# A change to a kernel

A Trainium2 kernel in raw Bass. Each change is traced through the code before it is run; then its result is given, and at the end why.

## The inputs

From the reference program:

~~~python
kernel_name = 'mk_prb_d4_jaxref_r8_775e81'
~~~

The reference program's inputs, by name, type and shape:

~~~text
L0_attn_inputs: float32 [16, 256, 128]
L0_attn_W_in: float32 [128, 512]
L0_attn_K_conv: float32 [4, 1, 256]
L0_attn_b_conv: float32 [256]
L0_attn_W_x: float32 [128, 96]
L0_attn_W_dt: float32 [64, 256]
L0_attn_b_dt: float32 [256]
L0_attn_A_log: float32 [256, 16]
L0_attn_D: float32 [256]
L0_attn_W_out: float32 [256, 128]
L0_attn_b_out: float32 [128]
L0_ffn_norm_weight: float32 [128]
L0_ffn_router_weight: float32 [16, 128]
L0_ffn_router_bias: float32 [16]
L0_ffn_fc1_weight: float32 [12, 512, 128]
L0_ffn_fc1_bias: float32 [12, 512]
L0_ffn_fc2_weight: float32 [12, 128, 512]
L0_ffn_fc2_bias: float32 [12, 128]
L0_ffn_constant_vectors: float32 [2, 128]
L1_attn_Wq: float32 [128, 128]
L1_attn_bq: float32 [128]
L1_attn_Wk: float32 [128, 128]
L1_attn_bk: float32 [128]
L1_attn_Wv: float32 [128, 128]
L1_attn_bv: float32 [128]
L1_attn_Wo: float32 [128, 128]
L1_attn_bo: float32 [128]
L1_ffn_w1: float32 [8, 352, 128]
L1_ffn_w2: float32 [8, 128, 352]
L1_ffn_w3: float32 [8, 352, 128]
L1_ffn_new_w1: float32 [1, 352, 128]
L1_ffn_new_w2: float32 [1, 128, 352]
L1_ffn_new_w3: float32 [1, 352, 128]
L1_ffn_gate_weight: float32 [8, 128]
L1_ffn_new_gate_weight: float32 [1, 128]
L1_ffn_gate_bias: float32 [1]
L2_attn_w_qkv: float32 [128, 384]
L2_attn_b_qkv: float32 [384]
L2_attn_a_q: float32 [8, 16]
L2_attn_b_q: float32 [16, 8]
L2_attn_a_v: float32 [8, 16]
L2_attn_b_v: float32 [16, 8]
L2_attn_w_proj: float32 [128, 128]
L2_attn_b_proj: float32 [128]
L2_ffn_ln_g: float32 [128]
L2_ffn_ln_b: float32 [128]
L2_ffn_attn_w: float32 [128, 128]
L2_ffn_attn_b: float32 [128]
L2_ffn_gate_w: float32 [128, 8]
L2_ffn_w1: float32 [8, 128, 512]
L2_ffn_b1: float32 [8, 512]
L2_ffn_w2: float32 [8, 512, 128]
L2_ffn_b2: float32 [8, 128]
L2_ffn_next_w: float32 [128, 128]
L2_ffn_next_b: float32 [128]
L3_attn_ln_g: float32 [128]
L3_attn_ln_b: float32 [128]
L3_attn_W_in: float32 [128, 640]
L3_attn_b_in: float32 [640]
L3_attn_W_out: float32 [256, 128]
L3_attn_b_out: float32 [128]
L3_attn_gamma_q: float32 [128]
L3_attn_beta_q: float32 [128]
L3_attn_gamma_k: float32 [128]
L3_attn_beta_k: float32 [128]
L3_ffn_wg: float32 [128, 8]
L3_ffn_w1: float32 [8, 128, 512]
L3_ffn_b1: float32 [8, 512]
L3_ffn_w2: float32 [8, 512, 128]
L3_ffn_b2: float32 [8, 128]
~~~

## The kernel

This version passes the check below. Parts that the changes do not touch are left out, as marked.

~~~python
from collections import namedtuple
from contextlib import ExitStack, contextmanager
import concourse.bass as bass
from concourse import mybir
F32 = mybir.dt.float32
BF16 = mybir.dt.bfloat16
I32 = mybir.dt.int32
ALU = mybir.AluOpType
ACT = mybir.ActivationFunctionType
AX_X = mybir.AxisListType.X
P = 128
D = 128
BATCH, T = 16, 256
N = BATCH * T
NT = N // P
# ... lines 16 to 20 left out
ROW, ID, WEIGHT, BLANKS = D + 2, D, D + 1, 4
# ... lines 22 to 47 left out
def section(nc, title, *names):
    sems = [nc.alloc_semaphore(f"{title}_{n}") for n in names]
    with ExitStack() as ctx:
        def sb(name, shape, dt=F32):
            return ctx.enter_context(nc.sbuf_tensor(f"{title}_{name}", shape, dt))
        yield namedtuple("Section", names + ("sems", "sb"))(*sems, sems, sb)
    nc.clear_and_free_semaphores(sems)
# ... lines 55 to 57 left out
def setup(nc, g, t, x_in):
    with section(nc, "setup", "filled", "consts") as s, nc.Block() as block:
# ... lines 60 to 66 left out
        def _(pool):
# ... lines 68 to 73 left out
            nc.gpsimd.iota(g.blank[:, :, ID].bitcast(I32), pattern=[[0, BLANKS]], base=2 * N, channel_multiplier=0,
                           allow_small_or_imprecise_dtypes=True).then_inc(s.consts, 1)
            for b in (g.ident, g.ident_b):
                nc.gpsimd.affine_select(out=b[:], in_=b[:], compare_op=ALU.not_equal, fill=1.0, base=0,
                                        pattern=[[-1, P]], channel_multiplier=1).then_inc(s.consts, 1)
            nc.gpsimd.affine_select(out=g.before[:], in_=g.before[:], compare_op=ALU.is_ge, fill=1.0, base=0,
                                    pattern=[[-1, P]], channel_multiplier=1).then_inc(s.consts, 1)
            pool.wait_ge(s.consts, 4)
def mark_rows(nc, g, marked, k, w):
    nc.gpsimd.iota(g.xn_row[:, :, ID].bitcast(I32), pattern=[[P, NT]], base=k * N, channel_multiplier=1,
                   allow_small_or_imprecise_dtypes=True).then_inc(marked, 1)
    nc.gpsimd.tensor_copy(g.xn_row[:, :, WEIGHT], w).then_inc(marked, 1)
def normalise(nc, g, title, src, dst, dst_t, scale_col=None, bias_col=None, pool_job=None,
              router=None, n_exp=0, disp=None, arriving=(), router_scale=None, prefetch=None, second=None, raw=False,
              table=None, beside=None):
    G = 4
    LB = 7
    RAW_ROOTS = 2
    with section(nc, title, "cols_in", "stats_done", "aggr_done", "var_ready", "std_ready", "rstd_step", "xn_ready",
# ... lines 93 to 115 left out
        with nc.Block() as block:
            @block.sync
            def _(sp):
# ... lines 119 to 134 left out
                if disp is not None and disp.shape[1] == ROW:
                    view = disp.rearrange("(p r) d -> p r d", p=P)
                    n = view.shape[1] // BLANKS * BLANKS
                    sp.dma_start(view[:, 0:n].rearrange("p (a b) d -> p a (b d)", b=BLANKS), rows(g.blank[:])[
                        :, None, :].to_broadcast([P, n // BLANKS, BLANKS * ROW])).then_inc(s.zeroed, 16)
                    if n < view.shape[1]:
                        blanks = 2
                        sp.dma_start(view[:, n:].rearrange("p a d -> p (a d)"), rows(g.blank[:, 0:view.shape[1] - n])
                                     ).then_inc(s.zeroed, 16)
                elif disp is not None:
                    rep = disp.shape[0] * D // P // 512
                    sp.dma_start(disp.rearrange("(p r) d -> p (r d)", p=P).rearrange("p (r c) -> p r c", c=512),
                                 g.zeros[:, None, :].to_broadcast([P, rep, 512])).then_inc(s.zeroed, 16)
                if job:
                    job.later_loads(sp)
                if disp is not None:
# ... lines 151 to 247 left out
            def _(act):
# ... lines 249 to 262 left out
                for b in range(NT // G):
# ... lines 264 to 267 left out
                    to = dst_t[:, b * G * P:(b + 1) * G * P]
                    if scale_col is not None:
                        nc.scalar.activation(to, g.ps[:, b % LB, :], ACT.Identity, scale=cols[:, 0:1],
                                             bias=cols[:, 1:2]).then_inc(s.t_ready, 1)
                    else:
                        nc.scalar.copy(to, g.ps[:, b % LB, :]).then_inc(s.t_ready, 1)
# ... lines 274 to 300 left out
    second_root(nc, dve, step, root, var, std, inv, r2)
def mamba_front(nc, g, t, u, gate_d, delta, bc_d, r, disp, ybuf, scattered, f):
    SHIFTS = ((1, 0), (0, -1), (2, 1), (3, 2))
    AT_COUNT, AT_SIGMOID = 3, 3
    CH = 512
    NCH = N // CH
# ... lines 307 to 317 stand in the diff
        b_dt = s.sb("b_dt", [P, DC])
        dtx = s.sb("dtx", [P, 2, CH])
        bc = s.sb("bc", [W, 2, CH])
        with ExitStack() as early:
            job = routing(nc, g, s, lambda name, shape, dt=F32: early.enter_context(
                nc.sbuf_tensor(f"route0_{name}", shape, dt)), t, "route0", E0, 2, CAP0, FIRST_MLP0, r, banks=(4, 5),
# ... lines 324 to 334 left out
        def cols(ch):
            return slice(ch * CH, (ch + 1) * CH)
        with nc.Block() as block:
            @block.sync
            def _(sp):
                for dst, src in ((w_dt_in, "m_w_dt_in"), (w_bc, "m_w_bc"), (w_dt, "m_w_dt"), (b_dt, "m_b_dt")):
                    sp.dma_start(dst[:], t[src]).then_inc(s.delta_in, 16)
                sp.dma_start(b_out[:], t["m_b_out"].to_broadcast([P, D])).then_inc(s.b_out_in, 16)
                for dst, src in ((f.a_neg, "m_a_log"), (f.d_col, "m_d"), (f.w_out, "m_w_out")):
                    sp.dma_start(dst[:], t[src]).then_inc(f.scan_in, 16)
                sp.dma_start(consts[:], t["f0_const"].to_broadcast([P, 2, D])).then_inc(s.b_out_in, 16)
                for k in range(2):
                    sp.dma_start(ybuf[k * N:(k + 1) * N, :].rearrange("(t p) d -> p t d", p=P),
                                 g.xn[:]).then_inc(s.rows_set, 16)
                def store_rows(ch):
                    sp.wait_ge(s.bc_done, ch + 1)
                    sp.dma_start(bc_d[0, :, cols(ch)], bc[:, ch % 2]).then_inc(bc_out[ch % 2], 16)
                for b in range(BATCH):
# ... lines 353 to 358 left out
                for p in range(2):
                    sp.wait_ge(gate_out[p], BATCH // 2 * 16)
                    sp.wait_ge(bc_out[p], NCH // 2 * 16)
                sp.wait_ge(s.rows_set, 32)
            @block.gpsimd
            def _(pool):
                job.gpsimd(pool)
# ... lines 366 to 379 stand in the diff
                    x = g.xn_t[:, cols(ch)]
                    if ch == 0:
                        pe.wait_ge(s.delta_in, 64)
                    elif ch == BESIDE + 1:
                        pe.wait_ge(s.act_done, BATCH)
                    else:
                        pe.wait_ge(s.dtx_done, before(ch) + 1)
                        pe.wait_ge(s.bc_done, before(ch) + 1)
                    nc.tensor.matmul(g.ps[:, dt_bank(ch), :], w_dt_in[:], x, start=True, stop=True)
                    nc.tensor.matmul(g.ps[0:W, bc_bank(ch), :], w_bc[:], x, start=True,
                                     stop=True).then_inc(s.dt_ready, 1)
                def steps(ch):
                    pe.wait_ge(s.dtx_done, ch + 1)
                    if ch == 0:
                        pe.wait_ge(s.r_done, 1)
                    elif ch != BESIDE + 1:
                        pe.wait_ge(s.zb_done, before(ch) + 1)
# ... lines 397 to 399 left out
                    ins.then_inc(s.z_ready, 1)
                for b in range(BATCH):
# ... lines 402 to 408 left out
                    if b >= 2:
                        pe.wait_ge(s.act_done, b - 1)
# ... lines 411 to 428 left out
            def _(act):
                def absolute(ch):
                    act.wait_ge(s.zb_done, ch + 1)
# ... lines 432 to 441 left out
                for b in range(BATCH):
# ... lines 443 to 454 left out
                    ins.then_inc(s.act_done, 1)
# ... lines 456 to 472 left out
            def _(dve):
                def take(ch):
                    dve.wait_ge(s.dt_ready, ch + 1)
                    if ch >= 2:
                        dve.wait_ge(s.z_ready, ch - 1)
                        dve.wait_ge(bc_out[ch % 2], ch // 2 * 16)
                    nc.vector.tensor_copy(dtx[:, ch % 2], g.ps[:, dt_bank(ch), :]).then_inc(s.dtx_done, 1)
                    nc.vector.tensor_copy(bc[:, ch % 2], g.ps[0:W, bc_bank(ch), :]).then_inc(s.bc_done, 1)
                def give(ch):
                    dve.wait_ge(s.z_ready, ch + 1)
                    for c in range(DC):
                        ins = nc.vector.tensor_scalar(delta[:, c, cols(ch)], g.ps[:, z_bank(ch) + c, :], b_dt[:, c:c + 1],
                                                      None, ALU.add)
                    ins.then_inc(s.zb_done, 1)
                def finish(ch):
                    dve.wait_ge(s.ln_done, ch + 1)
# ... lines 489 to 510 stand in the diff
                take(BESIDE)
                take(BESIDE + 1)
                give(BESIDE)
                give(BESIDE + 1)
                take(BESIDE + 2)
# ... lines 516 to 523 left out
def mamba_scan(nc, g, t, u, gate_d, delta, bc_d, disp, ybuf, r, scattered, f):
# ... lines 525 to 528 left out
    DA, E0_BANK, BO, E1_BANK = 0, 4, 5, 7
    Y_BANK = (3, 6)
    PIECES = TT // P
    RING, HELD, AHEAD, HELD_X = 3, 4, 6, 4
    NE, CT = E0 - FIRST_MLP0, CAP0 // P
    W2, B1, B2, WN = FC * P, 2 * FC * P, 2 * FC * P + FC, 2 * FC * P + FC + D
    FIRST, SPACING = NT - SCATTERED_IN_FRONT + 3, 6
    TURN, UP0, UP1, DOWN0, DOWN1 = 0, 2, 4, 6, 7
    A_TURN, A_UP0, A_UP1 = 2, 4, 6
    GRP, SLOTS = 4, 4
    NGRP = NT // GRP
    RESULT = DOWN1 + 5
    Q_LOAD = FIRST + SPACING * (NE - 1) + RESULT + 4
    Q_WEIGH, EACH = Q_LOAD + 2, 3
    JOINED = NB - 2
    names = [f"rows_in{j}" for j in range(NGRP)]
    with section(nc, "scan", *names, "skip_made", "zeroed", "du_ready", "bu_made",
                 "da_ready", "scan_done", "hc_ready", "sum_done", "yg_ready", "o_ready", "o_taken",
                 "gate_in", "b_in0", "b_in1", "b_in2", "b_in3", "c_in0", "c_in1", "c_in2", "c_in3", "ew_in0", "ew_in1", "ex_in0", "ex_in1", "ex_in2", "ex_in3", "turned", "xt_ready", "h_ready",
                 "act_done", "y_ready", "y_out", "stored", "weighted", "joined", "x_taken") as s:
        a_neg, d_col, w_out = f.a_neg, f.d_col, f.w_out
        d_diag = s.sb("d_diag", [P, DC, P])
        exp_centre = s.sb("exp_centre", [P, 1])
        du = s.sb("du", [P, 2, DC, TT])
        b_rows = s.sb("b_rows", [P, HELD, TT])
        c_rows = s.sb("c_rows", [P, HELD, TT])
        hc = s.sb("hc", [P, RING, TT])
        yg = s.sb("yg", [P, DC, TT])
        gate = s.sb("gate", [P, DC, TT])
        ew = s.sb("ew", [P, 2, WN])
# ... lines 559 to 565 stand in the diff
        rows_in = s.sems[:NGRP]
        join_bank = (E0_BANK, E1_BANK)
        ew_in, ex_in = (s.ew_in0, s.ew_in1), (s.ex_in0, s.ex_in1, s.ex_in2, s.ex_in3)
        b_in, c_in = (s.b_in0, s.b_in1, s.b_in2, s.b_in3), (s.c_in0, s.c_in1, s.c_in2, s.c_in3)
        def span(b):
            return slice(b * TT, (b + 1) * TT)
        def first(ap):
            return ap.rearrange("p (k t) -> p k t", t=T)[:, :, 0]
        def inner(ap):
            return ap.rearrange("p (k t) -> p k t", t=T)[:, :, 1:T]
        def phase(q, offset):
            e, rest = divmod(q - FIRST - offset, SPACING)
            return e if rest == 0 and 0 <= e < NE else None
        def weighted_at(q):
            j, rest = divmod(q - Q_WEIGH, EACH)
            return (j, rest) if 0 <= j < NGRP and rest < 2 else None
        def joined_at(q):
            j, rest = divmod(q - Q_WEIGH - 3, EACH)
            return j if rest == 0 and 0 <= j < JOINED else None
        with nc.Block() as block:
            @block.sync
            def _(sp):
# ... lines 588 to 591 left out
                def load_b(q):
                    if q >= NQ:
                        return
                    b, n = divmod(q, DS)
                    if q >= HELD:
                        sp.wait_ge(s.bu_made, (q - HELD + 1) * DC)
                    sp.dma_start(b_rows[:, q % HELD], bc_d[:, n, span(b)].to_broadcast([P, TT])).then_inc(b_in[q % HELD], 16)
                def load_c(q):
                    if q >= NQ:
                        return
                    b, n = divmod(q, DS)
                    if q >= HELD:
                        sp.wait_ge(s.hc_ready, (q - HELD + 1) * DC)
                    sp.dma_start(c_rows[:, q % HELD], bc_d[:, DS + n, span(b)].to_broadcast([P, TT])
                                 ).then_inc(c_in[q % HELD], 16)
                def load_weights(e):
                    if e >= 2:
                        sp.wait_ge(s.y_out, e - 1)
                    sp.dma_start(ew[:, e % 2], t["f0_packed"][e]).then_inc(ew_in[e % 2], 16)
                def load_tokens(e):
                    if e >= HELD_X:
                        sp.wait_ge(s.stored, (e - HELD_X + 1) * CT * 16)
                    sp.dma_start(exin[:, e % HELD_X], disp[e * CAP0:(e + 1) * CAP0, :].rearrange("(t p) d -> p t d", p=P)
                                 ).then_inc(ex_in[e % HELD_X], 16)
                def load_rows(j):
                    if j >= SLOTS:
                        sp.wait_ge(s.joined, j - SLOTS + 1)
                    for k in range(2):
                        at = k * N + j * GRP * P
                        sp.dma_start(gb[:, j % SLOTS, k], ybuf[at:at + GRP * P, :].rearrange("(t p) d -> p t d", p=P)
                                     ).then_inc(rows_in[j], 16)
# ... lines 623 to 628 left out
                for q in range(NQ):
                    b, n = divmod(q, DS)
                    load_b(q + HELD)
                    load_c(q + HELD)
                    if q == FIRST - 2:
                        sp.wait_ge(scattered, 2 * NT * 16)
                        for e in range(HELD_X):
                            load_tokens(e)
                    e = phase(q, DOWN1 + 2)
                    if e is not None and e + 2 < NE:
                        load_weights(e + 2)
                    e = phase(q, RESULT + 4)
                    if e is not None and e + HELD_X < NE:
                        load_tokens(e + HELD_X)
                    if q == Q_LOAD:
                        sp.wait_ge(s.stored, NE * CT * 16)
                        for j in range(SLOTS):
                            load_rows(j)
                    j = joined_at(q - 1)
                    if j is not None and j + SLOTS < NGRP:
                        load_rows(j + SLOTS)
                    if b >= 1 and n == 2:
                        load_gate(b)
            @block.gpsimd
            def _(pool):
                nc.gpsimd.memset(exp_centre[:], EXP_CENTRE).then_inc(s.zeroed, 1)
                def inputs(b, c):
                    nc.gpsimd.tensor_tensor(du[:, b % 2, c], delta[:, c, span(b)], u[:, c, span(b)],
                                            ALU.mult).then_inc(s.du_ready, 1)
                def give_back(e, i):
# ... lines 659 to 665 stand in the diff
                for q in range(NQ):
                    b, n = divmod(q, DS)
                    if n == 0:
                        pool.wait_ge(s.du_ready, (b + 1) * DC)
                    pool.wait_ge(b_in[q % HELD], (q // HELD + 1) * 16)
                    for c in range(DC):
                        i = q * DC + c
# ... lines 673 to 678 left out
                    if q < NT - SCATTERED_IN_FRONT:
                        for m in range(2):
                            scatter_choice(nc, pool, scattered, disp, g, r, 2 * (SCATTERED_IN_FRONT + q) + m)
                    for i in range(CT):
# ... lines 683 to 686 left out
            def _(pe):
# ... lines 688 to 693 left out
                def sum_states(i):
                    q, c = divmod(i, DC)
# ... lines 696 to 698 left out
                def project(b, k):
                    if k == 0:
# ... lines 701 to 703 left out
                        if b >= JOINED:
                            pe.wait_ge(s.weighted, 2 * (b + 1))
# ... lines 706 to 713 left out
                def join(j):
                    pe.wait_ge(s.weighted, 2 * (j + 1))
                    pe.wait_ge(s.o_taken, j + 1)
                    if j == 0:
                        pe.wait_ge(s.y_out, NE)
                        pe.wait_ge(s.act_done, NE * FC)
                    if j >= 2:
                        pe.wait_ge(s.x_taken, j - 1)
# ... lines 722 to 726 left out
                    ins.then_inc(s.joined, 1)
                def expert(q, part):
                    for half, offset in ((0, DOWN0), (1, DOWN1)):
# ... lines 730 to 732 left out
                        pe.wait_ge(s.act_done, (e + 1) * FC)
                        i = 2 * half + part
                        out = g.ps[:, E1_BANK, i * D:(i + 1) * D]
# ... lines 736 to 739 left out
                        if i == CT - 1:
                            ins.then_inc(s.y_ready, 1)
                    for half, offset in ((0, UP0), (1, UP1)):
# ... lines 743 to 748 left out
                        if half == 0 and part == 1 and e >= 1:
                            pe.wait_ge(s.y_out, e)
                        if half == 1:
                            pe.wait_ge(s.act_done, e * FC + part + 1)
                        f = 2 * half + part
                        nc.tensor.matmul(g.ps[:, (E0_BANK, E1_BANK)[part], :], ew[:, e % 2, f * P:(f + 1) * P], ext[:],
                                         start=True, stop=True).then_inc(s.h_ready, 1)
                    e = phase(q, TURN)
                    if e is not None and part == 1:
                        pe.wait_ge(ex_in[e % HELD_X], (e // HELD_X + 1) * 16)
                        if e >= 1:
                            pe.wait_ge(s.act_done, e * FC)
                        for i in range(CT):
                            ins = nc.tensor.transpose(g.ps[:, E0_BANK, i * P:(i + 1) * P], exin[:, e % HELD_X, i, 0:D],
                                                      g.ident[:])
                        ins.then_inc(s.turned, 1)
                for q in range(NQ):
                    b, n = divmod(q, DS)
# ... lines 767 to 784 left out
            def _(act):
                act.wait_ge(s.zeroed, 1)
                def decay(i):
                    q, c = divmod(i, DC)
                    b, n = divmod(q, DS)
# ... lines 790 to 797 left out
                def expert(q):
# ... lines 799 to 804 left out
                    for half, offset in ((0, A_UP0), (1, A_UP1)):
# ... lines 806 to 808 left out
                        for f, at in ((2 * half, E0_BANK), (2 * half + 1, E1_BANK)):
                            act.wait_ge(s.h_ready, e * FC + f + 1)
                            if e >= 1 and f == 0:
                                act.wait_ge(s.y_ready, e)
                            nc.scalar.activation(eht[:, f, :], g.ps[:, at, :], ACT.Gelu,
                                                 bias=ew[:, e % 2, B1 + f:B1 + f + 1]).then_inc(s.act_done, 1)
                def weigh(j, k):
                    if k == 0:
                        act.wait_ge(rows_in[j], 2 * 16)
# ... lines 818 to 820 left out
                    ins.then_inc(s.weighted, 1)
                def take_joined(j):
                    act.wait_ge(s.joined, j + 1)
                    nc.scalar.copy(rows(g.x[:, j * GRP:(j + 1) * GRP, :]), g.ps[:, join_bank[j % 2], :]).then_inc(s.x_taken, 1)
# ... lines 825 to 827 left out
                for q in range(NQ):
                    b, n = divmod(q, DS)
# ... lines 830 to 844 left out
            def _(dve):
                v = nc.vector
                def unit(i):
                    q, c = divmod(i, DC)
# ... lines 849 to 859 left out
                def gated(b, c):
                    dve.wait_ge(s.sum_done, ((b + 1) * DS - 1) * DC + c + 1)
                    if c == 0:
                        dve.wait_ge(s.gate_in, (b + 1) * 16)
                        if b >= 1:
                            dve.wait_ge(s.o_ready, b * PIECES)
# ... lines 866 to 874 stand in the diff
                    unit(2 * q)
                    if b >= 1 and n == 0:
                        gated(b - 1, 0)
                    e = phase(q, DOWN1 + 1)
                    if e is not None:
                        take_result(e)
# ... lines 881 to 885 left out
SCATTERED_IN_FRONT = 28
def scatter(nc, pool, done, src, disp, r, top, tiles=range(NT)):
    for i in tiles:
        for k in range(top):
            pool.indirect_dma_start(disp, bass.IndirectOffsetOnAxis(ap=r.scat_i[:, k, i:i + 1], axis=0),
                                    src[:, i, :], None, bounds_check=disp.shape[0] - 1,
                                    oob_is_err=False).then_inc(done, 16)
ROUTE = ("r_in", "r_iota", "r_step", "r_shift", "r_exp", "r_chosen", "r_pos", "r_placed", "r_done")
def mark_choice(nc, g, marked, k):
    nc.gpsimd.iota(g.xn_row[:, :, ID].bitcast(I32), pattern=[[P, NT]], base=k * N, channel_multiplier=1,
                   allow_small_or_imprecise_dtypes=True).then_inc(marked, 1)
def scatter_choice(nc, pool, done, disp, g, r, n):
    k, i = divmod(n, NT)
    pool.indirect_dma_start(disp, bass.IndirectOffsetOnAxis(ap=r.scat_i[:, k, i:i + 1], axis=0), g.xn_row[:, i, :], None,
                            bounds_check=disp.shape[0] - 1, oob_is_err=False).then_inc(done, 16)
def routing(nc, g, s, sb, t, title, n_exp, top, cap, first, r, banks=(1, 2), scale=None):
    E, K = n_exp, top
    LB, (POS, TOT) = 7, banks
    biased = title in ("route0", "route1")
# ... lines 905 to 932 left out
    def per_token(ap):
        return ap[:, :, None].to_broadcast([P, NT, E])
    def per_expert(ap):
        return ap[:, None, :].to_broadcast([P, NT, E])
    def sync(sp):
        if title == "route1":
            sp.dma_start(bias[:], t["f1_gate_b"].to_broadcast([P, E])).then_inc(s.r_in, 16)
    def tensor(pe):
        pe.wait_ge(s.r_chosen, 1)
        ch = chosen[:].rearrange("p t e -> p (t e)")
# ... lines 943 to 956 left out
    def vector_choice(dve):
# ... lines 958 to 962 left out
        elif biased:
# ... lines 964 to 973 left out
        elif not biased:
            c.step(v.tensor_copy(lg[:], lps))
        if biased:
# ... lines 977 to 1005 left out
    def vector_place(dve):
# ... lines 1007 to 1014 left out
        if cap is None:
# ... lines 1016 to 1022 left out
            c.step(v.tensor_tensor(cmp[:], jot[:, :, None].to_broadcast([1, TILES1, E]),
                                   ends[0:1, None, :].to_broadcast([1, TILES1, E]), ALU.is_ge))
# ... lines 1025 to 1029 left out
        if cap is None:
# ... lines 1031 to 1035 left out
            c.step(v.tensor_tensor(r.w[:], val[:], sm[:, None, :].to_broadcast([P, K, NT]), ALU.mult))
        else:
# ... lines 1038 to 1058 left out
            else:
# ... lines 1060 to 1063 left out
                c.step(v.tensor_tensor(r.w[:], val[:], sm[:, None, :].to_broadcast([P, K, NT]), ALU.mult))
            if first:
                for j in range(2):
                    c.step(v.scalar_tensor_tensor(out=scat[:], in0=rm[:], scalar=float(E - 2 - j), in1=r.w[:],
                                                  op0=ALU.is_equal, op1=ALU.mult))
                    c.step(v.tensor_tensor(r.const_w[:, j, :], scat[:, 0, :], scat[:, 1, :], ALU.add))
# ... lines 1070 to 1100 left out
def grouped(nc, g, s, sb, disp, ybuf, r, w13, w2):
# ... lines 1102 to 1109 left out
    x_in, stored = (s.x_in0, s.x_in1), (s.stored0, s.stored1)
    def load_tokens(sp, j):
        sp.dma_start(xin[:, j % 2, :], disp[j * P:(j + 1) * P, :]).then_inc(x_in[j % 2], 16)
    def first_tokens(sp):
        sp.wait_ge(r.scattered, 2 * NT * 16)
# ... lines 1115 to 1120 left out
    def tensor(pe):
# ... lines 1122 to 1126 left out
        def transpose(j):
# ... lines 1128 to 1130 left out
            if j >= 4:
                pe.wait_ge(s.y_out, j - 3)
            nc.tensor.transpose(g.ps[:, 4 * (j % 2), 0:P], xin[:, j % 2, :], g.ident[:]).then_inc(s.turned, 1)
        def up(j):
# ... lines 1135 to 1140 left out
            for m in range(2):
                ins = nc.tensor.matmul(g.ps[:, 4 * p + 1 + m, 0:H1], xt[:, p, :],
                                       rows(w13[:, bass.ds(expert[j], 1), m * H1:(m + 1) * H1]), start=True, stop=True)
# ... lines 1144 to 1152 left out
        def down(j):
# ... lines 1154 to 1157 left out
            if j >= 2:
                pe.wait_ge(s.y_out, j - 1)
            for c, (lo, n) in enumerate(H1_CUTS):
                ins = nc.tensor.matmul(g.ps[:, 4 * p, P:2 * P], ht[0:n, p, c, :],
                                       rows(w2[0:n, bass.ds(expert[j], 1), c * D:(c + 1) * D]),
                                       start=(c == 0), stop=(c == NH - 1))
            ins.then_inc(s.y_ready, 1)
# ... lines 1165 to 1176 left out
        pe.wait_ge(s.y_out, NJ)
    def scalar(act):
# ... lines 1179 to 1187 left out
        for j in range(NJ):
            silu(j + 1)
            act.wait_ge(s.ht_turned, j + 1)
            if j >= 2:
                act.wait_ge(s.y_ready, j - 1)
# ... lines 1193 to 1195 left out
    def vector(dve):
# ... lines 1197 to 1209 left out
        def give(j):
# ... lines 1211 to 1213 left out
            dve.wait_ge(s.y_ready, j + 1)
            if j >= 2:
                dve.wait_ge(stored[p], j // 2 * 16)
            nc.vector.tensor_copy(yo[:, p, :], g.ps[:, 4 * p, P:2 * P]).then_inc(s.y_out, 1)
# ... lines 1218 to 1226 left out
    def gpsimd(pool):
        for j in range(NJ):
            pool.wait_ge(s.y_out, j + 1)
            pool.dma_start(ybuf[j * P:(j + 1) * P, :], yo[:, j % 2, :]).then_inc(stored[j % 2], 16)
        for p in range(2):
            pool.wait_ge(stored[p], len(range(p, NJ, 2)) * 16)
# ... lines 1233 to 1236 left out
def layer1(nc, g, t, m_out):
    with ExitStack() as c:
# ... lines 1239 to 1243 left out
        disp = nc.dram_tensor("disp1", (TILES1 * P, D), F32, kind="Internal").ap()
        ybuf = nc.dram_tensor("ybuf1", (TILES1 * P, D), F32, kind="Internal").ap()
# ... lines 1246 to 1248 left out
        r.scattered, r.weights_in = m.scattered, m.weights_in
# ... lines 1250 to 1254 left out
        def prologue(loads, fill):
            with section(nc, "mixes", "mix_in0", "mix_in1") as mixes:
                k = lora_buffers(mixes.sb)
                def prefetch(sp):
                    lora_loads(sp, t, k, mixes.sems)
# ... lines 1260 to 1263 left out
                normalise(nc, g, "norm1", g.x, g.xn, g.xn_t, router=t["f1_gate"], n_exp=E1, disp=disp, prefetch=prefetch,
                          pool_job=pool_job, raw=True, table=ACT.Sigmoid,
                          beside=lambda s, sb: route_and_mix(nc, g, s, sb, t, r, k, mixes.sems, m_out, weights))
# ... lines 1267 to 1269 left out
def layer3(nc, g, t, out):
    with ExitStack() as c:
# ... lines 1272 to 1275 left out
        disp = nc.dram_tensor("disp3", (E3 * CAP3, ROW), F32, kind="Internal").ap()
        ybuf = nc.dram_tensor("ybuf3", (N, D), F32, kind="Internal").ap()
# ... lines 1278 to 1280 left out
def gated_and_experts(nc, g, t, out, disp, ybuf, r):
    EC = EG // P
    STEPS = 4 * BATCH
    CUTS = ((0, 3), (3, 2))
    NC = E3 * len(CUTS)
    CT, WIDE = CAP3 // P, 3 * P
    W2, B1, B2, WN = FC * P, 2 * FC * P, 2 * FC * P + FC, 2 * FC * P + FC + D
    FIRST = 31
    HELD = 3
    GRP = 4
    NGRP = NT // GRP
# ... lines 1292 to 1294 left out
    with section(nc, "gau", *ROUTE, *names, "w_in", "xs_ready", "turned", "xt_ready",
# ... lines 1296 to 1309 left out
        ex_in, ew_in, stored = (s.ex_in0, s.ex_in1, s.ex_in2), (s.ew_in0, s.ew_in1), (s.stored0, s.stored1)
        def weights(sp):
# ... lines 1312 to 1317 left out
            sp.dma_start(ybuf.rearrange("(p r) d -> p (r d)", p=P).rearrange("p (r c) -> p r c", c=512),
                         g.zeros[:, None, :].to_broadcast([P, NT * D // 512, 512])).then_inc(s.cleared, 16)
# ... lines 1320 to 1337 left out
        eyo = s.sb("eyo", [P, 2, CUTS[0][1], D])
        gb = s.sb("gb", [P, NT, D])
        gathered = s.sems[len(ROUTE):len(ROUTE) + NGRP]
# ... lines 1341 to 1348 left out
        with nc.Block() as block:
            @block.sync
            def _(sp):
                def load_weights(e):
                    sp.wait_ge(s.y_out, 2 * e - 2)
                    sp.dma_start(ew[:, e % 2], t["f3_packed"][e]).then_inc(ew_in[e % 2], 16)
                def load_tokens(e):
                    if e >= HELD:
                        for p in range(2):
                            sp.wait_ge(stored[p], landed(p, e - HELD + 1))
                    sp.dma_start(exin[:, e % HELD], disp[e * CAP3:(e + 1) * CAP3, :].rearrange("(t p) d -> p t d", p=P)
                                 ).then_inc(ex_in[e % HELD], 16)
                sp.wait_ge(s.scattered, NT * 16)
# ... lines 1362 to 1368 left out
                for p in range(2):
                    sp.wait_ge(stored[p], landed(p, E3))
                for j in range(NGRP):
                    tiles = slice(j * GRP, (j + 1) * GRP)
                    sp.dma_start(gb[:, tiles, :], ybuf.rearrange("(t p) d -> p t d", p=P)[:, tiles, :]
                                 ).then_inc(gathered[j], 16)
                for j in range(NGRP):
                    sp.wait_ge(s.combined, (j + 1) * GRP)
                    sp.wait_ge(s.f_taken, (j + 1) * GRP // QT)
                    tiles = slice(j * GRP, (j + 1) * GRP)
                    sp.dma_start(out.rearrange("(t p) d -> p t d", p=P)[:, tiles, :],
                                 g.x[:, tiles, :]).then_inc(s.out_done, 16)
                sp.wait_ge(s.out_done, NGRP * 16)
            @block.gpsimd
            def _(pool):
                nc.gpsimd.iota(g.xn_row[:, :, ID].bitcast(I32), pattern=[[P, NT]], base=0, channel_multiplier=1,
                               allow_small_or_imprecise_dtypes=True).then_inc(s.marked, 1)
                nc.gpsimd.memset(g.xn_row[:, :, WEIGHT], 0.0).then_inc(s.marked, 1)
                job.gpsimd(pool)
                pool.wait_ge(s.marked, 2)
                pool.wait_ge(s.r_placed, 1)
                for i in range(NT):
                    pool.indirect_dma_start(disp, bass.IndirectOffsetOnAxis(ap=r.scat_i[:, 0, i:i + 1], axis=0),
                                            g.xn_row[:, i, :], None, bounds_check=disp.shape[0] - 1,
                                            oob_is_err=False).then_inc(s.scattered, 16)
                    nc.gpsimd.tensor_tensor(g.x[:, i, :], g.x[:, i, :], g.xn[:, i, :], ALU.add).then_inc(s.x_step, 1)
                pool.wait_ge(s.cleared, 16)
                for c in range(NC):
                    lo, n = CUTS[c % 2]
                    pool.wait_ge(s.y_out, c + 1)
                    for i in range(n):
                        place = exin[:, c // 2 % HELD, lo + i, ID:ID + 1].bitcast(I32)
                        pool.indirect_dma_start(ybuf, bass.IndirectOffsetOnAxis(ap=place, axis=0), eyo[:, c % 2, i, :],
                                                None, bounds_check=N - 1, oob_is_err=False).then_inc(stored[c % 2], 16)
            @block.tensor
            def _(pe):
# ... lines 1405 to 1415 left out
                def project_uz(b):
                    if b >= BATCH:
                        return
                    pe.wait_ge(s.xt_ready, min(b + 2, BATCH) if b else 1)
                    if b >= 1:
                        pe.wait_ge(s.z_done, b)
                    nc.tensor.matmul(g.ps[:, Z_BANK, 0:T], w[:, 2 * EG:2 * EG + D], xt[:, b % 4], start=True,
                                     stop=True).then_inc(s.z_ready, 1)
# ... lines 1424 to 1466 left out
                def turn_tokens(c):
# ... lines 1468 to 1474 left out
                    if c >= 3:
                        pe.wait_ge(s.y_out, c - 2)
# ... lines 1477 to 1480 left out
                def up(c, half):
# ... lines 1482 to 1487 left out
                    for f in (2 * half, 2 * half + 1):
                        if 4 * c + f >= 2:
                            pe.wait_ge(s.act_done, 4 * c + f - 1)
                        nc.tensor.matmul(g.ps[:, H_BANK + f % 2, 0:n * P], ew[:, e % 2, f * P:(f + 1) * P],
                                         ext[:, c % 2, 0:n * P], start=True, stop=True).then_inc(s.h_ready, 1)
                def down(c):
# ... lines 1494 to 1496 left out
                    pe.wait_ge(s.act_done, 4 * c + 4)
                    if c >= 1:
                        pe.wait_ge(s.y_out, c)
# ... lines 1500 to 1505 left out
                    ins.then_inc(s.y_ready, 1)
# ... lines 1507 to 1703 left out
def projections(nc, g, s, sb, w, b, q_parts, k_parts, early_load):
# ... lines 1705 to 1710 left out
    stored = (s.p_stored0, s.p_stored1, s.p_stored2, s.p_stored3)
    def sync(sp):
        for ch in range(NCH):
# ... lines 1714 to 1724 left out
        for ch in range(NCH - PB, NCH):
# ... lines 1726 to 1728 left out
        for ch in range(NCH):
# ... lines 1730 to 1758 left out
        for ch in range(NCH):
# ... lines 1760 to 1784 left out
        for ch in range(NCH):
# ... lines 1786 to 1793 left out
def attention(nc, g, title, prologue, project, wv, bv, wo, bo, q_parts, k_parts, causal, scale, moe=None, disp=None,
              ybuf=None, r=None, dense=None):
# ... lines 1796 to 1799 left out
    RING = 4
# ... lines 1801 to 1810 left out
    GRP = 4
    NGRP = NT // GRP
# ... lines 1813 to 1820 left out
    with section(nc, title, *names, *PROJECT, "w_in", "filled", "ones_set", "consts", "biased", "qk_in0", "qk_in1", "qk_in2", "qk_in3",
# ... lines 1822 to 1884 left out
        with ExitStack() as early:
            parts = projections(nc, g, s, lambda name, shape, dt=F32: early.enter_context(
                nc.sbuf_tensor(f"{title}_{name}", shape, dt)), p_w, p_b, q_parts, k_parts, early_load)
# ... lines 1888 to 1893 left out
        on = s.sb("on", [P, QT, D])
# ... lines 1895 to 1923 left out
        with nc.Block() as block:
# ... lines 1925 to 1947 left out
            def _(pool):
# ... lines 1949 to 1957 left out
                if moe:
# ... lines 1959 to 1969 left out
                    for n in range(2 * NT):
                        i, k = divmod(n, 2)
                        pool.wait_ge(s.s_ready, fetch_step(n))
                        pool.indirect_dma_start(gathered_rows[k][:, i, :], None, ybuf,
                                                bass.IndirectOffsetOnAxis(ap=r.rows_i[:, k, i:i + 1], axis=0),
                                                bounds_check=ybuf.shape[0] - 1,
                                                oob_is_err=False).then_inc(gathered[i // GRP], 16)
# ... lines 1977 to 2296 left out
def dense_experts(nc, g, s, sb, t):
    MB, RUN = 2, N // 2 // E2
    C = MB * RUN
    CT = C // P
# ... lines 2301 to 2321 left out
    def tiles(e):
# ... lines 2323 to 2485 left out
def layer0(nc, g, t, x_in):
    with ExitStack() as l:
        n = (E0 - FIRST_MLP0) * CAP0
        disp = nc.dram_tensor("disp0", (n, ROW), F32, kind="Internal").ap()
        ybuf = nc.dram_tensor("ybuf0", (2 * N, D), F32, kind="Internal").ap()
# ... lines 2491 to 2496 left out
        r.const_w = l.enter_context(nc.sbuf_tensor("const_w0", [P, 2, NT], F32))
# ... lines 2498 to 2527 left out
def program(nc, t, out):
    with ExitStack() as ctx:
        def sb(name, shape, dt=F32):
            return ctx.enter_context(nc.sbuf_tensor(name, shape, dt))
        g = Names()
        g.ps = ctx.enter_context(nc.psum_tensor("banks", [P, 8, 512], F32))
# ... lines 2534 to 2540 left out
        g.before = sb("before", [P, P], BF16)
# ... lines 2542 to 2644 left out
~~~

## The check

Each version is built for the chip and then run in the instruction-level simulator with its race detector on. The run must end, and the outputs must be finite and agree with the reference within bounds. A version can fail by a data race, a semaphore race, a deadlock, NaN or inf, wrong values, a read of memory that it has not written, or a refusal by the build. The simulator fills memory that was never written with NaN and refuses most reads of bytes that still belong to an earlier tile. The race detector takes semaphore waits and drains, with what follows from them, as order. Queue order serves between TensorE's matmuls and transposes, except in the row-tile case below; on another engine it does not order a compute instruction's write after an earlier compute instruction's read, whatever the distance. It also counts as data races, when nothing orders them, two engines on one PSUM bank and 32-partition quadrant, reads included; two matmuls from different row tiles of one tiling mode into one bank and quadrant; and two Pool instructions in which different Q7 cores both read or both write the same 16 partitions, the cores being counted from each operand's start partition. A wait on an engine's compute instruction covers its earlier compute instructions. Most reads of SBUF or PSUM bytes last written under another tensor's name are refused, padding included.

## Change 1, to the kernel above

~~~diff
--- before.py
+++ after.py
@@ -307,11 +307,12 @@
     W = 2 * DS
     FROM, BESIDE = 6, 5
     with section(nc, "front", *ROUTE, "xz_ready", "gate_ready", "gate_out0", "gate_out1", "act_done", "biased",
-                 "marked", "const_added", "b_out_in", "rows_set", "delta_in", "dt_ready", "dtx_done", "z_ready", "zb_done", "bc_done",
+                 "marked", "const_made", "b_out_in", "rows_set", "delta_in", "dt_ready", "dtx_done", "z_ready", "zb_done", "bc_done",
                  "bc_out0", "bc_out1", "abs_done", "exp_done", "ln_done", "delta_done", "neg_a") as s:
         gate = s.sb("gate", [P, 2, DC, T])
         b_out = s.sb("b_out", [P, D])
         consts = s.sb("consts", [P, 2, D])
+        near = s.sb("near", [P, NT, D])
         w_dt_in = s.sb("w_dt_in", [P, P])
         w_bc = s.sb("w_bc", [P, W])
         w_dt = s.sb("w_dt", [P, DI])
@@ -366,14 +367,22 @@
                 mark_choice(nc, g, s.marked, 0)
                 pool.wait_ge(s.marked, 1)
                 pool.wait_ge(s.r_placed, 1)
-                for i in range(SCATTERED_IN_FRONT):
-                    pool.wait_ge(s.act_done, min(BATCH, 3 + i // 2))
-                    for n in (2 * i, 2 * i + 1):
-                        if n == NT:
-                            pool.wait_ge(scattered, NT * 16)
-                            mark_choice(nc, g, s.marked, 1)
-                            pool.wait_ge(s.marked, 2)
-                        scatter_choice(nc, pool, scattered, disp, g, r, n)
+                def add_near(n):
+                    i, half = divmod(n, 2)
+                    to = slice(half * D // 2, (half + 1) * D // 2)
+                    if half == 0:
+                        pool.wait_ge(s.const_made, NT + i + 1)
+                    nc.gpsimd.tensor_tensor(g.x[:, i, to], g.x[:, i, to], near[:, i, to], ALU.add).then_inc(s.biased, 1)
+                for n in range(2 * SCATTERED_IN_FRONT):
+                    if n == NT:
+                        pool.wait_ge(scattered, NT * 16)
+                        mark_choice(nc, g, s.marked, 1)
+                        pool.wait_ge(s.marked, 2)
+                    pool.wait_ge(s.act_done, min(BATCH, 3 + n // 4))
+                    scatter_choice(nc, pool, scattered, disp, g, r, n)
+                    add_near(n)
+                for n in range(2 * SCATTERED_IN_FRONT, 2 * NT):
+                    add_near(n)
             @block.tensor
             def _(pe):
                 def chunk(ch):
@@ -489,22 +498,20 @@
                     d = delta[:, :, cols(ch)]
                     nc.vector.scalar_tensor_tensor(out=d, in0=d, scalar=0.0, in1=e[:, :, cols(ch)],
                                                    op0=ALU.max, op1=ALU.add).then_inc(s.delta_done, 1)
-                def add_consts(j, tiles):
+                def make_near(j, tiles):
                     for i in tiles:
-                        nc.vector.scalar_tensor_tensor(out=g.x[:, i, :], in0=consts[:, j, :], scalar=r.const_w[:, j, i:i + 1],
-                                                       in1=g.x[:, i, :], op0=ALU.mult,
-                                                       op1=ALU.add).then_inc(s.const_added, 1)
+                        nc.vector.scalar_tensor_tensor(out=near[:, i, :], in0=consts[:, j, :], scalar=r.const_w[:, j, i:i + 1],
+                                                       in1=near[:, i, :] if j else b_out[:], op0=ALU.mult,
+                                                       op1=ALU.add).then_inc(s.const_made, 1)
                 job.vector(dve)
                 dve.wait_ge(s.b_out_in, 32)
-                nc.vector.tensor_tensor(g.x[:], g.x[:], b_out[:, None, :].to_broadcast([P, NT, D]),
-                                        ALU.add).then_inc(s.biased, 1)
-                dve.wait_ge(s.biased, 1)
+                for j in range(2):
+                    if j:
+                        dve.wait_ge(s.const_made, NT)
+                    make_near(j, range(NT))
                 dve.wait_ge(s.delta_in, 64)
                 take(0)
                 for ch in range(1, BESIDE):
-                    if ch == 3:
-                        dve.wait_ge(s.const_added, NT)
-                    add_consts((ch - 1) // 2, range((ch - 1) % 2 * NT // 2, ((ch - 1) % 2 + 1) * NT // 2))
                     give(ch - 1)
                     take(ch)
                 give(BESIDE - 1)
@@ -559,7 +566,7 @@
         exin = s.sb("exin", [P, HELD_X, CT, ROW])
         ext = s.sb("ext", [P, CAP0])
         eht = s.sb("eht", [P, FC, CAP0])
-        eyo = s.sb("eyo", [P, CT, D])
+        eyo = s.sb("eyo", [P, 2, CT, D])
         free = g.xn_t[:].rearrange("p (k t) -> p k t", t=TT)
         bu = free[:, 0:AHEAD]
         gb = g.xn[:].rearrange("p (j k i) d -> p j k i d", j=SLOTS, k=2)
@@ -659,7 +666,7 @@
                     if i == 0:
                         pool.wait_ge(s.y_out, e + 1)
                     place = exin[:, e % HELD_X, i, ID:ID + 1].bitcast(I32)
-                    pool.indirect_dma_start(ybuf, bass.IndirectOffsetOnAxis(ap=place, axis=0), eyo[:, i, :], None,
+                    pool.indirect_dma_start(ybuf, bass.IndirectOffsetOnAxis(ap=place, axis=0), eyo[:, e % 2, i, :], None,
                                             bounds_check=ybuf.shape[0] - 1, oob_is_err=False).then_inc(s.stored, 16)
                 for c in range(DC):
                     inputs(0, c)
@@ -866,9 +873,9 @@
                     v.tensor_tensor(yg[:, c], g.ps[:, Y_BANK[c], :], gate[:, c], ALU.mult).then_inc(s.yg_ready, 1)
                 def take_result(e):
                     dve.wait_ge(s.y_ready, e + 1)
-                    if e >= 1:
-                        dve.wait_ge(s.stored, e * CT * 16)
-                    v.tensor_tensor(eyo[:], g.ps[:, E1_BANK, :].rearrange("p (t d) -> p t d", d=D),
+                    if e >= 2:
+                        dve.wait_ge(s.stored, (e - 1) * CT * 16)
+                    v.tensor_tensor(eyo[:, e % 2], g.ps[:, E1_BANK, :].rearrange("p (t d) -> p t d", d=D),
                                     ew[:, e % 2, None, B2:B2 + D].to_broadcast([P, CT, D]), ALU.add).then_inc(s.y_out, 1)
                 for q in range(NQ):
                     b, n = divmod(q, DS)
~~~

### Trace

1. The diff, hunk by hunk.
 - Front names: `const_added` becomes `const_made`, and a new SBUF tensor `near` [P, NT, D] in F32 is added (32·128·4 = 16 KiB per partition).
 - Front Pool: the scatter loop is flattened over n. `add_near` adds halves of `near` into `g.x` and increments `s.biased`.
 - Front DVE: `add_consts` becomes `make_near`, run before `take(0)`. The whole-tile `g.x` add, its wait on `biased`, and the adds between chunks go away.
 - Scan: `eyo` gains a leading dimension of 2.
 - `give_back`: reads `eyo[:, e % 2, i, :]`.
 - `take_result`: writes `eyo[:, e % 2]`. Its wait goes from `stored >= e*CT*16` for e >= 1 to `(e - 1)*CT*16` for e >= 2.

2. Space. `near` adds 16 KiB to the front section and `eyo` adds CT·D·4 bytes to the scan. `i = 2 * half + part` with `if i == CT - 1` gives CT = 4, so `eyo` adds 2 KiB. Most other allocations of both sections are left out, so no total can be formed.

3. Flattened scatter loop. NT = 32 and `SCATTERED_IN_FRONT = 28`, so n runs 0..55.
 - Old act wait: 3 + i//2 with n = 2i or 2i+1. New wait: 3 + n//4. For n = 0, 30, 55 these are 3, 10, 16 in both forms.
 - At n = 32 the wait `scattered >= NT * 16` comes when exactly 32 scatters have been issued, so only their full completion meets it. The iota of `g.xn_row` then rewrites the IDs safely, and `marked >= 2` precedes the next scatter. This closes.

4. Who writes `near` before it is read? With j = 0, `in1` is `b_out[:]`, so all 32 tiles are written without reading `near`.
 - `dve.wait_ge(s.b_out_in, 32)` covers the two loads, `b_out` and `consts`.
 - For j = 1, `dve.wait_ge(s.const_made, NT)` orders the 32 writes before the in-place reads.
 - The operands are [P, D] tiles with a [P, 1] scalar, all F32 in SBUF from partition 0, so the two tensor inputs share a start quadrant.

5. Is `r.const_w` ready, now that the `biased` wait after the large add is gone? The Trainium skill's VectorE page says the drain after an instruction does not make a read after write on that engine safe.
 - `const_w[:, 0]` is written in a `c.step`, and the next two steps rewrite `scat`, which that step reads. A stepping helper that orders one step after another therefore also completes that write. The body of `c.step` is left out.
 - `const_w[:, 1]` is read only after the `const_made >= 32` wait, which covers earlier DVE work. No fault is shown.

6. Pool adds. For n = 0 the wait is `const_made >= 33`, the j = 1 write of tile 0. For n = 30, i = 15, it is 48. For n = 62, i = 31, it is 64, which is the total number of increments.
 - Each half is 64 columns and the two halves are disjoint. Odd n relies on the wait of the even n before it on the same queue, which covers the whole tile.
 - Operands are SBUF from partition 0, so every Q7 core stays on its own partitions. No PSUM is involved.
 - 56 trips plus n = 56..63 cover all 32 tiles once.

7. Could the front deadlock? The Pool waits on `const_made`, which the DVE produces after routing and two loads. `make_near` waits on nothing from the Pool. No printed front engine waits for `biased`. No cycle appears.

8. Is the last `biased` increment ordered before the section clears its semaphores, and `g.x` before the scan reads it? The final Pool instruction carries `.then_inc(s.biased, 1)` and no printed wait follows. This rests on whether leaving `nc.Block()` drains the engines, which is not printed. It stays open as a risk and carries no verdict.

9. Scan, the buffer arithmetic. `take_result(2)` overwrites slot 0, last read by the four scatters of expert 0. The new wait is `stored >= (2 - 1)*4*16 = 64`. For e = 3 it is 128, covering experts 0 and 1. As totals, these match the number of scatters that must be finished.

10. Can other increments meet the 64? Every scatter of every expert increments the same semaphore: `.then_inc(s.stored, 16)`.
 - Old code: the scatters of expert 1 wait for `y_out >= 2`, which comes from `take_result(1)`. That waited for `stored >= 64` while only expert 0's four scatters had been issued, so 64 meant all of them.
 - New code: `take_result(1)` has no wait on `stored`, since e = 1 fails `if e >= 2`. It waits only for `y_ready >= 2` and raises `y_out` to 2.
 - `give_back(1, 0)` waits `y_out >= 2` and nothing else, so expert 1's scatters can be issued while expert 0's are still in flight.

11. Does anything stop expert 1's scatters before the wait in `take_result(2)`? The body of `give_back` is fully printed: one wait on `y_out`, then the DMA.
 - `take_result(2)` runs at q = FIRST + 12 + 8 = FIRST + 20. The line that picks the trip for `give_back(1, i)` is left out, but its only printed condition on expert results is `y_out`, raised at FIRST + 14.
 - `y_ready >= 3`, the other wait of `take_result(2)`, comes from PE matmuls. The printed waits on that path are on `y_out`, `act_done` and `ex_in`, none on `stored`.

12. Does one queue make the count safe? The Trainium skill's DMA page says a DMA runs on up to 16 engines that finish independently, and that two DMAs in flight sharing one semaphore can let a wait pass early, because the later DMA's early completions fill the count. It asks for one semaphore per slot in flight.
 - Example: expert 0's last scatter has posted 15 of 16, so the count is 63. One engine finishing its part of expert 1's first scatter makes 64, and the DVE overwrites `eyo[:, 0]` while expert 0's last share may still be reading it.
 - Other double-buffered stores of the kernel split their semaphore: `stored[j % 2]` in `grouped`, `stored[c % 2]` in `gated_and_experts`. Here `stored` stays single.

13. Other waits on `stored`. `load_tokens(4)` waits for 64 before replacing expert 0's `exin` slot, which also holds the scatter indices. It was sound through the old wait of step 10 and now has the same ambiguity. The final `sp.wait_ge(s.stored, NE * CT * 16)` is the full total and stays sound.

14. Is the pattern reached? `for e in range(HELD_X)` loads tokens of experts 0..3, so NE is at least 4 and `take_result(2)` runs. The wait for 64 is always in the program, with eight scatters able to feed it.

15. Weighing. The front rewrite closes at its riskiest access, the Pool read of `near`, by `pool.wait_ge(s.const_made, NT + i + 1)`; the front's end and its space are not fully visible. The certain defect is in the scan: a partial wait on `stored` that increments of two experts can meet. The overwrite of `eyo` is its data-side consequence, but the ambiguous wait comes first. The forecast is a semaphore race on `stored`.

Verdict before the run: it fails with a semaphore race (chance of passing: 13 in 100).

### Result

The version failed with a semaphore race.

~~~text
SemaphoreRace: SP (I-1658) waits for semaphore $149 scan_stored >= 64, which can be met by Pool (I-2252) (incremented it to 16), Pool (I-2260) (incremented it to 32), Pool (I-2269) (incremented it to 48), Pool (I-2277) (incremented it to 64) and also by Pool (I-2269) (incremented it to 48), Pool (I-2277) (incremented it to 64), Pool (I-2297) (incremented it to 80), Pool (I-2305) (incremented it to 96): on hardware the wait may pass after either.
~~~

## Trying a fix

Step 13 found this wait, by step 10's argument: SP's `scan_stored >= 64` is `load_tokens(4)`; likely I-2252 to I-2277 are expert 0's scatters, I-2297 and I-2305 expert 1's. Ordering each expert's scatters after the previous expert's completion mends every partial count and keeps both `eyo` slots.

~~~diff
--- before.py
+++ after.py
@@ -666,4 +666,6 @@
                     if i == 0:
                         pool.wait_ge(s.y_out, e + 1)
+                        if e >= 1:
+                            pool.wait_ge(s.stored, e * CT * 16)
                     place = exin[:, e % HELD_X, i, ID:ID + 1].bitcast(I32)
                     pool.indirect_dma_start(ybuf, bass.IndirectOffsetOnAxis(ap=place, axis=0), eyo[:, e % 2, i, :], None,
~~~

At each new wait only the scatters of experts below `e` have been issued, so its count is their full total. Later increments follow that wait, which makes the partial waits in `load_tokens` and `take_result` unambiguous. The DVE may still fill the other `eyo` slot. The Pool waits only for DMAs already issued, so no cycle appears. The front's last `biased` increment remains the main risk of a hidden second fault. Chance of passing: 87 in 100.

The patched version passed the check.

The run confirms that ordering the scatters makes the partial counts unambiguous; the patched version was not run on a chip. The patch cures the fault but orders more than the data need: it gives up overlap between two experts' scatters and holds back later Pool work, while the DVE may still fill the other slot. One semaphore per slot, as in `grouped`, is another mend. The lines that call `give_back` are left out: the mapping of instructions to experts, and the try's claim that only scatters of experts below `e` have been issued at each new wait, both take the calls to come expert by expert.

## Why change 1 failed

The deciding rule is the Trainium skill's DMA page: two DMAs in flight on one semaphore can let a wait pass early. Later increments are safe if ordered after the wait or after those it counted. Before the change, the wait on `s.stored` in `take_result(1)` gave that second order. A chip can be harmed (not run): `take_result(2)` could overwrite `eyo[:, 0]` while an engine that is behind still reads it for expert 0's scatter. For `exin` slot 0, which holds the scatter indices, harm is not shown, since the GPSIMD cores generate the descriptors before the DMA engines move the data.

The trace in hindsight. The forecast was right for the right cause. Steps 10 and 12 decided it. The trace put `take_result(2)` on DVE foremost; the message names SP, the wait of step 13. The DVE wait has the same ambiguity by the code, but no message reports it.

Two steps are false. Step 2 says "Most other allocations of both sections are left out"; the `s.sb` lines of the scan, from `d_diag` to `eyo`, are all printed, and so are many of the front's. No total can be formed all the same, because the buffers of `routing` and of the outer scopes are left out. Step 5 says "the next two steps rewrite `scat`"; only the next one does, the other writes `r.const_w[:, 1, :]`. Nothing in the verdict depends on either.

Steps 2, 5, 8 and 11 rested partly on left-out lines. The patched version keeps the front and the doubled `eyo`, which settles space and step 8's open end for the check only.

To carry over. When a wait that kept DMAs on one semaphore apart is removed or relaxed, as here with a doubled buffer, check every partial wait on that semaphore, on all engines, for increments that it does not count and that are ordered neither after it nor after those it counts. A separate semaphore per slot is what the DMA page asks for; ordering each turn's DMAs after the previous turn's completion also makes the count sound, at the price of their overlap.
